# Attention stage start-up: order of the first loads, the mix-row store and the output-weight split across the SP, ACT and DVE queues

A Trainium2 kernel in raw Bass, reviewed for correctness before it was run.

## The reference

~~~python
import numpy as np
import jax
import jax.numpy as jnp
def _softmax(x, axis=-1):
    return jax.nn.softmax(x, axis=axis)
def _gelu(x):
    return jax.nn.gelu(x, approximate=True)
def _silu(x):
    return jax.nn.silu(x)
def _sigmoid(x):
    return jax.nn.sigmoid(x)
def _layernorm(x, axis=-1, eps=1e-05):
    m = jnp.mean(x, axis=axis, keepdims=True)
    v = jnp.var(x, axis=axis, keepdims=True)
    return (x - m) / jnp.sqrt(v + eps)
def _scatter_add(tgt, idx, src, axis=0):
    return tgt.at[idx].add(src)
def _segment_sum(src, seg, n):
    return jax.ops.segment_sum(src, seg, n)
kernel_name = 'mk_gps_d1_gnn_r8_6fa1f9'
def setup_inputs(seed: int=0):
    np.random.seed(seed)
    _w = jnp.asarray
    def _rec_inputs():
        import jax
        import jax.numpy as jnp
        _gk = jax.random.key(seed)
        x = -0.0002117 + 1 * jax.random.normal(jax.random.fold_in(_gk, 1), (6250, 512), jnp.float32)
        _s = jax.random.randint(jax.random.fold_in(_gk, 2), (50000,), 0, 6250, jnp.int32)
        _d = jax.random.randint(jax.random.fold_in(_gk, 3), (50000,), 0, 6250, jnp.int32)
        _loop = jnp.arange(6250, dtype=jnp.int32)
        src = jnp.concatenate([_s, _d, _loop])
        dst = jnp.concatenate([_d, _s, _loop])
        _o = jnp.argsort(dst, stable=True)
        src = src[_o]
        dst = dst[_o]
        edge_attr_64 = 0.000189758 + 1.00013 * jax.random.normal(jax.random.fold_in(_gk, 12), (106250, 64), jnp.float32)
        return (x, src, dst, edge_attr_64)
    x, src, dst, edge_attr_64 = _rec_inputs()
    def _L0_gnn_setup():
        import jax, jax.numpy as jnp
        import numpy as np
        N_NODES = 6250
        N_EDGES = 100000
        NODE_IN = 512
        EDGE_IN = 64
        HID = 1024
        key = jax.random.key(seed)
        ks = jax.random.split(key, 6)
        x = jax.random.normal(ks[0], (N_NODES, NODE_IN), dtype=jnp.float32)
        edge_index = jax.random.randint(ks[1], (2, N_EDGES), 0, N_NODES, dtype=jnp.int64)
        edge_attr = jax.random.normal(ks[2], (N_EDGES, EDGE_IN), dtype=jnp.float32)
        u = jnp.zeros((1, 16), dtype=jnp.float32)
        batch = jnp.zeros((N_NODES,), dtype=jnp.int64)
        s1 = 1.0 / np.sqrt(NODE_IN + EDGE_IN)
        s2 = 1.0 / np.sqrt(HID)
        W1 = jax.random.normal(ks[3], (NODE_IN + EDGE_IN, HID), dtype=jnp.float32) * s1
        b1 = jnp.zeros((HID,), dtype=jnp.float32)
        W2 = jax.random.normal(ks[4], (HID, NODE_IN), dtype=jnp.float32) * s2
        b2 = jnp.zeros((NODE_IN,), dtype=jnp.float32)
        return {'x': x, 'edge_index': edge_index, 'edge_attr': edge_attr, 'u': u, 'batch': batch, 'W1': W1, 'b1': b1, 'W2': W2, 'b2': b2}
    _L0_gnn_all = _L0_gnn_setup()
    _L0_gnn_in = {k: v for k, v in _L0_gnn_all.items() if k in ('u', 'W1', 'b1', 'W2', 'b2')}
    del _L0_gnn_all
    def _L0_mix_setup():
        import jax, jax.numpy as jnp
        import numpy as np
        key = jax.random.key(seed)
        k1, k2, k3 = jax.random.split(key, 3)
        B, S, E = (4, 512, 512)
        x = jax.random.normal(k1, (B, S, E), dtype=jnp.float32)
        lim_qkv = float(np.sqrt(6.0 / (E + 3 * E)))
        W_qkv = jax.random.uniform(k2, (3 * E, E), minval=-lim_qkv, maxval=lim_qkv, dtype=jnp.float32)
        b_qkv = jnp.zeros((3 * E,), dtype=jnp.float32)
        lim_out = float(np.sqrt(6.0 / (E + E)))
        W_out = jax.random.uniform(k3, (E, E), minval=-lim_out, maxval=lim_out, dtype=jnp.float32)
        b_out = jnp.zeros((E,), dtype=jnp.float32)
        return {'x': x, 'W_qkv': W_qkv, 'b_qkv': b_qkv, 'W_out': W_out, 'b_out': b_out}
    _L0_mix_all = _L0_mix_setup()
    _L0_mix_in = {k: v for k, v in _L0_mix_all.items() if k in ('W_qkv', 'b_qkv', 'W_out', 'b_out')}
    del _L0_mix_all
    def _L0_ffn_setup():
        import jax, jax.numpy as jnp
        import numpy as np
        B, S, D, E, O = (1024, 256, 512, 16, 512)
        key = jax.random.key(seed)
        k_x, k_wg, k_bg, k_we, k_be = jax.random.split(key, 5)
        scale_g = 1.0 / np.sqrt(D)
        scale_e = 1.0 / np.sqrt(D)
        return {'x': jax.random.normal(k_x, (B, S, D), dtype=jnp.float32), 'Wg': jax.random.uniform(k_wg, (D, E), jnp.float32, -scale_g, scale_g), 'bg': jax.random.uniform(k_bg, (E,), jnp.float32, -scale_g, scale_g), 'We': jax.random.uniform(k_we, (E, D, O), jnp.float32, -scale_e, scale_e), 'be': jax.random.uniform(k_be, (E, O), jnp.float32, -scale_e, scale_e)}
    _L0_ffn_all = _L0_ffn_setup()
    _L0_ffn_in = {k: v for k, v in _L0_ffn_all.items() if k in ('Wg', 'bg', 'We', 'be')}
    del _L0_ffn_all
    return {'x': x, 'src': src, 'dst': dst, 'edge_attr_64': edge_attr_64, 'L0_gnn_u': _L0_gnn_in['u'], 'L0_gnn_W1': _L0_gnn_in['W1'], 'L0_gnn_b1': _L0_gnn_in['b1'], 'L0_gnn_W2': _L0_gnn_in['W2'], 'L0_gnn_b2': _L0_gnn_in['b2'], 'L0_mix_W_qkv': _L0_mix_in['W_qkv'], 'L0_mix_b_qkv': _L0_mix_in['b_qkv'], 'L0_mix_W_out': _L0_mix_in['W_out'], 'L0_mix_b_out': _L0_mix_in['b_out'], 'L0_ffn_Wg': _L0_ffn_in['Wg'], 'L0_ffn_bg': _L0_ffn_in['bg'], 'L0_ffn_We': _L0_ffn_in['We'], 'L0_ffn_be': _L0_ffn_in['be']}
def reference(x, src, dst, edge_attr_64, L0_gnn_u, L0_gnn_W1, L0_gnn_b1, L0_gnn_W2, L0_gnn_b2, L0_mix_W_qkv, L0_mix_b_qkv, L0_mix_W_out, L0_mix_b_out, L0_ffn_Wg, L0_ffn_bg, L0_ffn_We, L0_ffn_be):
    import jax
    import jax.numpy as jnp
    def _L0_gnn_ref(x, edge_index, edge_attr, u, batch, W1, b1, W2, b2):
        import jax, jax.numpy as jnp
        import numpy as np
        N_NODES = 6250
        N_EDGES = 100000
        NODE_IN = 512
        EDGE_IN = 64
        HID = 1024
        col = edge_index[1]
        summed = jax.ops.segment_sum(edge_attr, col, num_segments=x.shape[0])
        count = jax.ops.segment_sum(jnp.ones((edge_attr.shape[0],), dtype=x.dtype), col, num_segments=x.shape[0])
        agg = summed / jnp.maximum(count, 1.0)[:, None]
        h = jnp.concatenate([x, agg], axis=-1)
        h = jax.nn.relu(h @ W1 + b1)
        return x + h @ W2 + b2
    def _L0_mix_ref(x, W_qkv, b_qkv, W_out, b_out):
        import jax, jax.numpy as jnp
        import numpy as np
        B, S, E = x.shape
        H = 8
        D = E // H
        qkv = x @ W_qkv.T + b_qkv
        qkv = qkv.reshape(B, S, H, 3 * D)
        q, k, v = jnp.split(qkv, 3, axis=-1)
        q = jax.nn.sigmoid(q)
        k = jax.nn.sigmoid(k)
        i = jnp.sum(q * jnp.sum(k, axis=1, keepdims=True), axis=3, keepdims=True)
        o = jnp.sum(k * jnp.sum(q, axis=1, keepdims=True), axis=3, keepdims=True)
        i_hat = jnp.sum(q * jnp.sum(k / o, axis=1, keepdims=True), axis=3, keepdims=True)
        o_hat = jnp.sum(k * jnp.sum(q / i, axis=1, keepdims=True), axis=3, keepdims=True)
        vw = v * jax.nn.softmax(o_hat, axis=1)
        kv = jnp.einsum('bshd,bshe->bsde', k, vw)
        r = jnp.einsum('bshd,bsde->bshe', q / i, kv) * jax.nn.sigmoid(i_hat)
        values = r.reshape(B, S, E)
        return values @ W_out.T + b_out
    def _L0_ffn_ref(x, Wg, bg, We, be):
        import jax, jax.numpy as jnp
        import numpy as np
        B, S, D, E, O = (1024, 256, 512, 16, 512)
        scores = jax.nn.softmax(jnp.mean(x, axis=1) @ Wg + bg, axis=-1)
        idx = jnp.argmax(scores, axis=-1)
        gate = jnp.take_along_axis(scores, idx[:, None], axis=-1)
        W_sel = We[idx]
        b_sel = be[idx]
        y = jnp.einsum('bsd,bdo->bso', x, W_sel) + b_sel[:, None, :]
        return gate[:, :, None] * y
    edge_index = jnp.stack([src, dst])
    batch0 = jnp.zeros((6250,), jnp.int32)
    xn = _layernorm(x, axis=-1)
    x = x + _L0_gnn_ref(xn, edge_index, edge_attr_64, L0_gnn_u, batch0, L0_gnn_W1, L0_gnn_b1, L0_gnn_W2, L0_gnn_b2) + _L0_mix_ref(xn[None], L0_mix_W_qkv, L0_mix_b_qkv, L0_mix_W_out, L0_mix_b_out)[0]
    x = x + _L0_ffn_ref(_layernorm(x, axis=-1)[None], L0_ffn_Wg, L0_ffn_bg, L0_ffn_We, L0_ffn_be)[0]
    return x
_drawn_inputs = setup_inputs
def setup_inputs(seed=0):
    import zlib
    import numpy as np
    out = dict(_drawn_inputs(seed))
    spreads = {'L0_gnn_u': (0.0, 0.1),
     'L0_gnn_b1': (0.0, 0.1),
     'L0_gnn_b2': (0.0, 0.1),
     'L0_mix_b_qkv': (0.0, 2.0),
     'L0_mix_b_out': (0.0, 0.1)}
    factors = {'L0_mix_W_qkv': 200.0,
     'L0_mix_W_out': 200.0,
     'L0_ffn_Wg': 28.439,
     'L0_ffn_bg': 200.0,
     'L0_ffn_be': 8.0}
    for name, (base, spread) in spreads.items():
        noise = np.random.default_rng([zlib.crc32(name.encode()), seed]).standard_normal(out[name].shape)
        drawn = base * np.exp(spread * noise) if base else spread * noise
        out[name] = jnp.asarray(drawn.astype(out[name].dtype))
    for name, factor in factors.items():
        out[name] = (out[name] * factor).astype(out[name].dtype)
    return out
~~~

## The kernel before

This version passed the check below.

Parts that the change does not touch are left out, as marked.

~~~python
from contextlib import ExitStack
import concourse.bass as bass
from concourse import mybir
ALU = mybir.AluOpType
ACT = mybir.ActivationFunctionType
AX = mybir.AxisListType
F32 = mybir.dt.float32
F32R = mybir.dt.float32r
I32 = mybir.dt.int32
I16 = mybir.dt.int16
P = 128
TOKENS = 6250
DIM = 512
HEADS = 8
HDIM = DIM // HEADS
EDGES = 106250
EDIM = 64
HID = 1024
EXPERTS = 16
CH = DIM // P
QK = 2 * CH
JH = HID // P
BT = 512
HALF = BT // 2
FULL = TOKENS // BT
TAIL = TOKENS - FULL * BT
NB = FULL + 1
GT = P // HEADS
EPS = 1e-5
ROWS = 32
NG = FULL * CH + 1
MIX_PARTS = ((0, 8), (8, FULL * CH), (FULL * CH, NG))
TABLES = 6
TROWS = 6400
ECOLS = EDIM + 1
BATCH = 8
SLOTS = 4
LEAD = 3
KEPT = 9
WHOLE = EDGES // (BATCH * P)
LEFT = [((EDGES - WHOLE * BATCH * P) // P, P), (1, EDGES % P)]
NBATCH = WHOLE + len(LEFT)
TILES = WHOLE * BATCH + sum(m for m, rows in LEFT)
# ... lines 44 to 66 left out
EARLY = 3
SHARE_A = [5, 5, 4, 5, 4, 5, 4, 4, 5, 4, 4, 4, 1]
SHARE_B = [1, 1, 1, 1, 1, 1, 1, 1, 1, 1, 1, 1, 0]
SHARE_C = [1, 0, 0, 1, 0, 0, 1, 0, 0, 1, 0, 0, 0]
SHARE_D = [3, 3, 2, 3, 2, 3, 2, 3, 2, 3, 2, 3, 1]
ZEROED_FROM = 5
# ... lines 73 to 98 left out
class Edges:
    def __init__(self, ctx, nc, c, p_sum):
        self.c, self.p_sum = c, p_sum
        self.sums, self.row = c.edge_sums, c.edge_row
        def sb(what, shape, dt=F32):
            return [ctx.enter_context(nc.sbuf_tensor(f"edge_{what}{k}", shape, dt)) for k in range(SLOTS)]
        def sem(what):
            return c.whole.enter_context(nc.semaphore(f"edge_{what}"))
# ... lines 107 to 113 left out
        self.sel = [ctx.enter_context(nc.sbuf_tensor(f"edge_sel{k}", [P, 4, P], F32)) for k in range(2)]
# ... lines 115 to 122 left out
        self.sums_free = sem("sums_free")
    def load(self, sp, g, k):
        if isinstance(g, int) and g >= NBATCH:
            return
# ... lines 127 to 238 left out
class Weights:
    def __init__(self, c, items):
# ... lines 241 to 246 left out
        c.weights_split += len(items)
    def load(self, sp, first=0, last=None):
        for (src, raw, hi, lo), loaded in list(zip(self.items, self.loaded))[first:last]:
            sp.dma_start(raw, src).then_inc(loaded, 16)
    def split_hi(self, act, first=0, last=None):
        for i, (src, raw, hi, lo) in list(enumerate(self.items))[first:last]:
            act.wait_ge(self.loaded[i], self.landed[i])
            act.activation(hi, raw, ACT.Copy).then_inc(self.hi_ready, 1)
    def split_lo(self, dve, first=0, last=None):
        for i, (src, raw, hi, lo) in list(enumerate(self.items))[first:last]:
            dve.wait_ge(self.hi_ready, self.split + i + 1)
            dve.tensor_tensor(lo, raw, hi.bitcast(F32), ALU.subtract).then_inc(self.lo_ready, 1)
    def wait(self, eng, count=None):
        eng.wait_ge(self.lo_ready, self.split + (count or len(self.items)))
def products(pe, out, left, right, first=True, last=True):
# ... lines 262 to 268 left out
class Norm:
    def __init__(self, ctx, sem_ctx, nc, c, name, banks):
        def sb(what, shape, dt=F32):
            return ctx.enter_context(nc.sbuf_tensor(f"{name}_{what}", shape, dt))
        def sem(what):
            return sem_ctx.enter_context(nc.semaphore(f"{name}_{what}"))
# ... lines 275 to 279 left out
        with nc.sbuf_tensor(f"{name}_early", [P, 2 * CH * BT], F32) as self.early:
# ... lines 281 to 295 left out
        self.split = [sem("split")]
    def load(self, sp, b, k, n):
        if n == BT:
            sp.dma_start(self.x[k][:, :, :], self.c.x[bass.ds(b * BT, n), :].rearrange("(s p) d -> p s d", p=P)
# ... lines 300 to 346 left out
    def views(self, k, n, s):
        r = subtiles(n)[s]
        bank = self.banks[s % len(self.banks)][:, :].rearrange("p (c t) -> p c t", c=CH)[:, :, 0:r]
        return bank, self.hi[k][:, :, s * P:s * P + r], self.lo[k][:, :, s * P:s * P + r]
    def split_hi(self, act, b, k, n, s):
        act.wait_ge(self.turned, b * CH + (s + 1))
        bank, hi, lo = self.views(k, n, s)
        act.activation(hi, bank, ACT.Copy).then_inc(self.hi_ready, 1)
    def split_lo(self, dve, b, k, n, s):
        dve.wait_ge(self.hi_ready, b * CH + (s + 1))
        bank, hi, lo = self.views(k, n, s)
# ... lines 358 to 373 left out
def constants_stage(nc, c):
    with ExitStack() as ctx:
        sel_f = ctx.enter_context(nc.sbuf_tensor("sel_f", [ROWS, QK, P], F32))
        spare_i = ctx.enter_context(nc.sbuf_tensor("spare_i", [P, 1], I32))
        feat_i = ctx.enter_context(nc.sbuf_tensor("feat_i", [P, CH], I32))
        EACH = EDGES // P
        dst_i = ctx.enter_context(nc.sbuf_tensor("dst_i", [P, EACH + EDGES % P], I32))
        dst_h = ctx.enter_context(nc.sbuf_tensor("dst_h", [P, EACH + EDGES % P], I16))
        expert_i = ctx.enter_context(nc.sbuf_tensor("expert_i", [1, EXPERTS], I32))
        filled, converted, biases_in = [
            c.whole.enter_context(nc.semaphore(name)) for name in ("filled", "converted", "biases_in")]
# ... lines 385 to 428 left out
def project_stage(nc, c, edges):
    me = Shared()
    share = Share(EARLY, SHARE_A)
    with ExitStack() as ctx:
        def sb(what, shape, dt=F32):
            return ctx.enter_context(nc.sbuf_tensor(f"pr_{what}", shape, dt))
        def bank(what):
            return ctx.enter_context(nc.psum_tensor(f"pr_{what}", [P, BT], F32))
        def sem(what):
            return c.whole.enter_context(nc.semaphore(f"pr_{what}"))
        W3 = 3 * DIM
        RING = 4
        PAIR = 2 * BT
# ... lines 442 to 468 left out
    OUTS = QK + JH
# ... lines 470 to 484 left out
    def sp_program(sp):
# ... lines 486 to 504 left out
        zero_table(sp, 5)
        edges.load(sp, SLOTS, 0)
        edges.load(sp, SLOTS + 1, 1)
        def body(b, k, n, after):
            batches = spread(share.batches(b), 4)
            for i in range(4):
                for batch in batches.get(i, []):
                    edges.load_ahead(sp, *batch)
                if i == 0 and later_size(b, 2):
                    sp.wait_ge(norm.xn_ready, b * CH + CH)
                    sp.sem_inc(c.passed, 1)
                    norm.load(sp, b + 2, k, later_size(b, 2))
                if i == 0:
                    sp.wait_ge(v_bank_free, b * CH + (2 + len(subtiles(n))))
# ... lines 519 to 541 left out
    def pe_program(pe):
# ... lines 543 to 548 left out
        for q in range(2):
            edges.sum_tile(pe, 2, 2, q)
        weights.wait(pe, 2)
        def body(b, k, n, after):
            pe.wait_ge(norm.split[0], b * CH + len(subtiles(n)))
            quads = quad_at(b, k)
            for g, (kind, i) in enumerate(groups(n)):
                if kind == "v":
                    r = subtiles(n)[i]
# ... lines 558 to 561 left out
                else:
                    e = i if kind == "qk" else QK + i
                    hi, lo = (w_hi, w_lo) if kind == "qk" else (w1_hi, w1_lo)
                    if e == QK:
                        weights.wait(pe, 4)
                    pe.wait_ge(out_free, b * OUTS + e + 1)
                    cut = slice(i * P, (i + 1) * P)
# ... lines 569 to 575 left out
    def act_program(act):
# ... lines 577 to 581 left out
        for s in range(CH):
            norm.split_hi(act, 0, 0, BT, s)
        for q in range(2):
            edges.keep(act, 2, 2, q)
        weights.split_hi(act, 0, 2)
        act.sem_inc(out_free, 2)
        def body(b, k, n, after):
            quads = quad_at(b, k)
            for g, (kind, i) in enumerate(groups(n)):
                if kind != "v":
                    e = i if kind == "qk" else QK + i
# ... lines 593 to 607 left out
                if b == 0 and g == 3:
                    weights.split_hi(act, 2, 4)
                if after and g == 4:
                    norm.deviation(act, b + 1, after)
                if after and 7 <= g < 7 + len(subtiles(after)):
                    if g == 7:
                        act.wait_ge(weights.lo_ready, 4)
                        act.wait_ge(out_mm, b * OUTS + 1)
                    norm.split_hi(act, b + 1, 1 - k, after, g - 7)
        all_blocks(act, 2, body)
    def dve_program(dve):
# ... lines 619 to 630 left out
        dve.memset(c.sums[:, :], 0.0).then_inc(added, 1)
        weights.split_lo(dve, 0, 2)
        dve.wait_ge(bias_v_in, 16)
        def body(b, k, n, after):
            quads = quad_at(b, k)
            for g, (kind, i) in enumerate(groups(n)):
                if b == 0 and g == 0:
                    for quad in quads.get(0, []):
# ... lines 639 to 654 left out
                if b == 0 and g in (5, 6):
                    weights.split_lo(dve, g - 3, g - 2)
                if after and 6 <= g < 6 + len(subtiles(after)):
                    norm.normalise(dve, b + 1, 1 - k, after, g - 6)
                    if g == 6:
                        norm.keep_scales(dve, b + 1, after)
                if after and 7 <= g < 7 + len(subtiles(after)):
                    norm.split_lo(dve, b + 1, 1 - k, after, g - 7)
                if kind == "h" and i == 4:
                    dve.wait_ge(out_free, b * OUTS + (2 + QK))
# ... lines 665 to 715 left out
def norms_stage(nc, c, edges, before):
# ... lines 717 to 719 left out
    with ExitStack() as ctx:
        def sb(what, shape, dt=F32):
            return ctx.enter_context(nc.sbuf_tensor(f"nm_{what}", shape, dt))
        def bank(what):
            return ctx.enter_context(nc.psum_tensor(f"nm_{what}", [P, BT], F32))
        def sem(what):
            return c.whole.enter_context(nc.semaphore(f"nm_{what}"))
        U = 3
        WIDE = 3
# ... lines 729 to 740 left out
    def sp_program(sp):
        before.over(sp)
        def load(b):
            if b >= U:
                sp.wait_ge(taken, (b - U) * QK + CH)
# ... lines 746 to 749 left out
        for b in range(U):
            load(b)
        for b in range(NB):
            for batch in share.batches(b):
                edges.load_ahead(sp, *batch)
            if b + U < NB:
                load(b + U)
    def pe_program(pe):
        before.over(pe)
# ... lines 759 to 767 left out
        def turn(b):
            pe.wait_ge(io_kept, b + 1)
            if b:
                pe.wait_ge(inverted, b)
            for s, w in enumerate(subtiles(sizes[b])):
                mm = pe.transpose(t_bank[0:w, s * P:(s + 1) * P], io[b % 2][:, s * P:s * P + w], c.ident[:, :])
            mm.then_inc(turned, 1)
        def turn_back(b):
            pe.wait_ge(r_split, b + 1)
            if b:
                pe.wait_ge(r_ready, b)
            for s, w in enumerate(subtiles(sizes[b])):
                mm = pe.transpose(r_bank[0:ROWS, s * P:s * P + w],
                                  turned_r[b % 2][0:w, s, :, :].rearrange("p j m -> p (j m)").bitcast(F32),
# ... lines 782 to 881 left out
def scale_stage(nc, c, edges, before):
# ... lines 883 to 885 left out
    with ExitStack() as ctx:
        def sb(what, shape, dt=F32):
            return ctx.enter_context(nc.sbuf_tensor(f"sc_{what}", shape, dt))
        def bank(what):
            return ctx.enter_context(nc.psum_tensor(f"sc_{what}", [P, BT], F32))
        def sem(what):
            return c.whole.enter_context(nc.semaphore(f"sc_{what}"))
        U = 3
        PAIRS = HEADS * HEADS
# ... lines 895 to 907 left out
        EACH = EDGES // P
        need_of, need_by, need_f = sb("need_of", [P, 1]), sb("need_by", [P, NB]), sb("need_f", [NB, 1])
        c.mix_ready = sem("mix_ready")
        me.io_mm = io_mm
    def heads_of(t, side):
# ... lines 913 to 915 left out
    def sp_program(sp):
        before.over(sp)
        def load(b):
            if b >= U:
                sp.wait_ge(io_mm, b - U + 1)
            load_halves(sp, c, q[b % U], 0, b).then_inc(q_in[b % U], 16)
        for b in range(U):
            load(b)
        for b in range(NB):
            for batch in share.batches(b):
                edges.load_ahead(sp, *batch)
            if b + U < NB:
                load(b + U)
    def pe_program(pe):
        before.over(pe)
# ... lines 931 to 938 left out
        def turn(b):
            pe.wait_ge(io_kept, b + 1)
            if b >= 2:
                pe.wait_ge(noted, b - 1)
            for s, w in enumerate(subtiles(sizes[b])):
                mm = pe.transpose(t_bank[b % 2][0:w, s * P:(s + 1) * P], io[b % 2][:, s * P:s * P + w], c.ident[:, :])
            mm.then_inc(turned, 1)
# ... lines 946 to 977 left out
    def dve_program(dve):
# ... lines 979 to 1028 left out
        dve.wait_ge(end_dve, 8)
        for i, (g0, g1) in enumerate(MIX_PARTS):
            dve.tensor_tensor(c.mix_sb[:, g0:g1, :].rearrange("p g (a h) -> p g a h", a=HEADS),
                              weight[:, g0:g1, :].unsqueeze(3).to_broadcast([P, g1 - g0, HEADS, HEADS]),
                              gate[:, g0:g1, :].unsqueeze(2).to_broadcast([P, g1 - g0, HEADS, HEADS]), ALU.mult
                              ).then_inc(c.mix_ready, 1)
    def over(eng):
        eng.wait_ge(end_dve, 7)
    me.sp, me.pe, me.act, me.dve, me.over, me.last = sp_program, pe_program, act_program, dve_program, over, share.last
    return me
def attend_stage(nc, c, edges, before):
# ... lines 1040 to 1043 left out
    with ExitStack() as ctx:
        def sb(what, shape, dt=F32):
            return ctx.enter_context(nc.sbuf_tensor(f"at_{what}", shape, dt))
        def bank(what):
            return ctx.enter_context(nc.psum_tensor(f"at_{what}", [P, BT], F32))
        def sem(what):
            return c.whole.enter_context(nc.semaphore(f"at_{what}"))
        GROUPS = BT // GT
        STEPS = 4
        NEAR = P // 2
# ... lines 1054 to 1068 left out
        x.append(sb("x1", [P, CH, DIM]))
        mix = [c.mix0, sb("mix1", [P, GROUPS, P])]
        q.append(sb("q1", [P, HEADS, BT // 2]))
        kk.append(sb("k1", [P, HEADS, BT // 2]))
# ... lines 1073 to 1078 left out
        acc = [bank(f"acc{k}") for k in range(2)]
        weights = Weights(c, [(c.w_out.rearrange("(j p) d -> p j d", p=P), x[1][:, :, :],
                                             wo_hi[:, :, :], wo_lo[:, :, :])])
        bias_in, prepared = sem("bias_in"), sem("prepared")
        mix_stored = [sem(f"mix_stored{i}") for i in range(len(MIX_PARTS))]
        mix_in, qk_in, v_in, x_in = [[sem(f"{what}_in{k}") for k in range(2)] for what in ("mix", "qk", "v", "x")]
        kt_ready, scored, near_ready, mixed = sem("kt_ready"), sem("scored"), sem("near_ready"), sem("mixed")
        hi_or_mix, r_ready = sem("hi_or_mix"), sem("r_ready")
# ... lines 1087 to 1099 left out
    def mix_part(b):
        return [i for i, (g0, g1) in enumerate(MIX_PARTS) if g0 <= b * CH < g1][0]
    def load_first_mix(eng, first):
        eng.wait_ge(mix_stored[mix_part(0)], 16)
        for t in range(first, GT, 2):
            eng.dma_start(mix[0][t * HEADS:(t + 1) * HEADS, :, t * HEADS:(t + 1) * HEADS],
                          c.mix[t:t + (GROUPS - 1) * GT + 1:GT, :].rearrange("g (a h) -> a g h", a=HEADS)
                          ).then_inc(mix_in[0], 16)
    def mix_parts_of(b):
        full, left = sizes[b] // GT, sizes[b] % GT * HEADS
        return [(P, 0, full)] + ([(left, full, full + 1)] if left else [])
    def load_factors(sp, b):
        sp.wait_ge(mix_stored[mix_part(b)], 16)
        if b >= 3:
            sp.wait_ge(hi_or_mix, spread_at(b - 2))
        rows = c.mix.rearrange("t (a h) -> (t a) h", a=HEADS)
        for m, g0, g1 in mix_parts_of(b):
            at = (b * GROUPS + g0) * P
            sp.dma_start(factors[b % 2][0:m, g0:g1, :],
                         rows[at:at + (g1 - g0 - 1) * P + m, :].rearrange("(g p) h -> p g h", p=m)
                         ).then_inc(mix_in[b % 2], 16)
    def factors_landed(b):
# ... lines 1122 to 1126 left out
    EARLY_FREE = 11
    FIRST = 4
    def quads_at(b):
        return spread(share.quads(b)[FIRST if b == 0 else 0:], 6)
    def sp_program(sp):
        def load_qk(b):
            for half, r in enumerate([BT // 2, BT // 2] if b < FULL else [TAIL]):
                for side, dst in enumerate((q[b % 2], kk[b % 2])):
                    rows = slice(half * HDIM, (half + 1) * HDIM)
                    if r == HALF:
# ... lines 1137 to 1143 left out
        def load_v(b):
            rows = c.v.rearrange("t (h e) -> (t h) e", h=HEADS)
            full = sizes[b] // GT
            sp.dma_start(v[b % 2][:, 0:full, :], rows[b * BT * HEADS:b * BT * HEADS + full * P, :]
                         .rearrange("(g p) e -> p g e", p=P)).then_inc(v_in[b % 2], 16)
            left = sizes[b] % GT * HEADS
            if left:
                at = b * BT * HEADS + full * P
                sp.dma_start(v[b % 2][0:left, full, :], rows[at:at + left, :]).then_inc(v_in[b % 2], 16)
        def load_x(b):
            n = sizes[b]
            if n == BT:
                sp.dma_start(x[b % 2][:, :, :], c.x[block_at(b), :].rearrange("(s p) d -> p s d", p=P)
                             ).then_inc(x_in[b % 2], 16)
            else:
                sp.dma_start(x[b % 2][0:n, 0, :], c.x[block_at(b), :]).then_inc(x_in[b % 2], 16)
        sp.wait_ge(before.io_mm, EARLY_FREE)
        load_qk(0)
        weights.load(sp)
        load_v(0)
        sp.dma_start(bias[:, :], c.b2.partition_broadcast(P)).then_inc(bias_in, 16)
        sp.dma_start(bias_out[:, :], c.b_out.partition_broadcast(P)).then_inc(bias_in, 16)
        for i, (g0, g1) in enumerate(MIX_PARTS):
            sp.wait_ge(c.mix_ready, i + 1)
            if (g1 - 1) * P < TOKENS - P:
                sp.dma_start(c.mix[g0 * P:g1 * P, :].rearrange("(s p) f -> p s f", p=P), c.mix_sb[:, g0:g1, :]
                             ).then_inc(mix_stored[i], 16)
            else:
                sp.dma_start(c.mix[g0 * P:TOKENS, :], c.mix_sb[0:TOKENS - g0 * P, g0, :]).then_inc(mix_stored[i], 16)
            if i == 0:
                load_first_mix(sp, 0)
        before.over(sp)
        load_qk(1)
        load_x(0)
        weights.wait(sp)
        def store(b):
            n = sizes[b]
            sp.wait_ge(acc_free, b * CH + len(subtiles(n)))
            if n == BT:
                sp.dma_start(c.base[block_at(b), :].rearrange("(s p) d -> p s d", p=P), done[b % 2][:, :, :]
                             ).then_inc(stored[b % 2], 16)
            else:
                sp.dma_start(c.base[block_at(b), :], done[b % 2][0:n, 0, :]).then_inc(stored[b % 2], 16)
        for b in range(NB):
            batches = share.batches(b)
            for batch in batches[:1]:
                edges.load_ahead(sp, *batch)
            if b + 1 < NB:
                if b:
                    sp.wait_ge(scored, b * STEPS)
                    load_qk(b + 1)
                    sp.wait_ge(mixed, b * STEPS)
                load_v(b + 1)
                for ahead in [1, 2] if b == 0 else [b + 2]:
                    if ahead < NB:
                        load_factors(sp, ahead)
            if b:
                store(b - 1)
            for batch in batches[1:2]:
                edges.load_ahead(sp, *batch)
            if b + 1 < NB:
                if b:
                    sp.wait_ge(rest_ready, b * CH)
                load_x(b + 1)
            for batch in batches[2:]:
                edges.load_ahead(sp, *batch)
        me.preload(sp)
        store(NB - 1)
    def pe_program(pe):
        def scores(b, step):
            n, u = sizes[b], step // 2
            if step % 2 == 0:
                pe.wait_ge(kt_ready, b * 2 + (u + 1))
            if b * STEPS + step:
                pe.wait_ge(near_ready, b * STEPS + step)
            both = [groups(n, step, half) for half in range(2)]
            for j in range(len(both[0])):
                for half in range(2):
                    if j < len(both[half]):
                        t, w = both[half][j]
                        rows = slice(half * HDIM, (half + 1) * HDIM)
                        mm = pe.matmul(s_bank[half][0:w * HEADS, j * P:j * P + w * HEADS],
# ... lines 1226 to 1264 left out
        for b in range(NB):
# ... lines 1266 to 1273 left out
            if sizes[b] == BT:
# ... lines 1275 to 1282 left out
                if b == 0:
                    weights.wait(pe)
                output(b, 0)
                output(b, 1)
# ... lines 1287 to 1292 left out
    def act_program(act):
# ... lines 1294 to 1306 left out
            bank = r_bank[i % 2][:, :].rearrange("p (c t) -> p c t", c=CH)[:, :, 0:r]
            act.activation(r_hi[i % 2][:, :, 0:r], bank, ACT.Copy).then_inc(hi_or_mix, 1)
        def keep(quads, at):
            for quad in quads.get(at, []):
                edges.keep(act, *quad)
        def spread_mix(b, quarter):
            if quarter == 0:
                act.wait_ge(mix_in[b % 2], factors_landed(b))
                act.wait_ge(near_ready, (b - 1) * STEPS)
            if b == 1 and quarter == 0:
                act.wait_ge(prepared, 1)
            for m, g0, g1 in mix_parts_of(b):
                for t in range(quarter * 4, quarter * 4 + 4):
                    op = act.activation(mix[b % 2][0:m, g0:g1, t * HEADS:(t + 1) * HEADS],
                                        factors[b % 2][0:m, g0:g1, :], ACT.Copy, scale=own[0:m, t:t + 1])
            if quarter == 3:
                op.then_inc(hi_or_mix, 1)
        by_token(0, 0)
        weights.split_hi(act)
        by_token(0, 1)
        for quad in share.quads(0)[:2]:
            edges.keep(act, *quad)
        load_first_mix(act, 1)
        for quad in share.quads(0)[2:FIRST]:
            edges.keep(act, *quad)
        for b in range(NB):
            quads = quads_at(b)
            if sizes[b] == BT:
                keep(quads, 0)
                split_r(b, 0)
                split_r(b, 1)
                spread_mix(b + 1, 0)
                keep(quads, 1)
                spread_mix(b + 1, 1)
                keep(quads, 2)
                spread_mix(b + 1, 2)
                by_token(b + 1, 0)
                spread_mix(b + 1, 3)
                keep(quads, 3)
                if b + 1 < FULL:
                    by_token(b + 1, 1)
                split_r(b, 2)
                split_r(b, 3)
                keep(quads, 4)
# ... lines 1351 to 1355 left out
    def dve_program(dve):
        def neighbours(b, step):
# ... lines 1358 to 1365 left out
            for half in range(2):
# ... lines 1367 to 1369 left out
                if whole:
                    op = dve.tensor_tensor(near[step % 2][half][:, 0:whole, :],
                                           s_bank[half][:, 0:whole * P].rearrange("p (j f) -> p j f", f=P),
                                           mix[b % 2][:, at:at + whole, :], ALU.mult)
                if whole < len(gs):
                    m = gs[-1][1] * HEADS
                    op = dve.tensor_tensor(near[step % 2][half][0:m, whole, 0:m],
                                           s_bank[half][0:m, whole * P:whole * P + m],
                                           mix[b % 2][0:m, at + whole, 0:m], ALU.mult)
            op.then_inc(near_ready, 1)
        def split_r(b, i):
# ... lines 1381 to 1395 left out
        def finish(b, i):
# ... lines 1397 to 1400 left out
            if i == 0 and b == 0:
                for part in mix_stored:
                    dve.wait_ge(part, 16)
            dve.wait_ge(acc_mm, b * CH + (i + 1))
            dve.wait_ge(rest_ready, b * CH + (i + 1))
            dve.scalar_tensor_tensor(out=done[b % 2][0:r, s, :], in0=acc[i % 2][0:r, :],
                                     scalar=c.shift[0:r, b * CH + s:b * CH + s + 1], in1=rest[i % 2][0:r, :],
                                     op0=ALU.add, op1=ALU.add).then_inc(acc_free, 1)
        def select(quads, at):
            for quad in quads.get(at, []):
                edges.select(dve, *quad)
        def rows(quads, at):
            for quad in quads.get(at, []):
                edges.rows(dve, *quad)
        before.over(dve)
        for quad in share.quads(0)[:FIRST]:
            edges.select(dve, *quad)
            edges.rows(dve, *quad)
        neighbours(0, 0)
        weights.split_lo(dve)
        dve.tensor_reduce(own[:, :], c.ident[:, :].rearrange("p (t h) -> p t h", h=HEADS), AX.X, ALU.add
                          ).then_inc(prepared, 1)
        dve.wait_ge(bias_in, 32)
        dve.tensor_tensor(bias[:, :], bias[:, :], bias_out[:, :], ALU.add).then_inc(prepared, 1)
        dve.wait_ge(prepared, 2)
        for b in range(NB):
            quads = quads_at(b)
            if b == 0:
                select(quads, 0)
            neighbours(b, 1)
            if b:
                residual(b - 1, 2)
                residual(b - 1, 3)
            select(quads, 1)
            rows(quads, 0)
            if b:
                finish(b - 1, 2)
            if sizes[b] == BT:
                select(quads, 2)
                if b:
                    finish(b - 1, 3)
                residual(b, 0)
                residual(b, 1)
                neighbours(b, 2)
                select(quads, 3)
                split_r(b, 0)
                split_r(b, 1)
                neighbours(b, 3)
                rows(quads, 1)
                rows(quads, 2)
                select(quads, 4)
                rows(quads, 3)
                neighbours(b + 1, 0)
                select(quads, 5)
                finish(b, 0)
                split_r(b, 2)
                finish(b, 1)
                split_r(b, 3)
                rows(quads, 4)
                select(quads_at(b + 1), 0)
                rows(quads, 5)
            else:
                rows(quads, 1)
# ... lines 1464 to 1476 left out
def front_stages(nc, c):
    with ExitStack() as ctx:
        edges = Edges(ctx, nc, c, [ctx.enter_context(nc.psum_tensor(f"edge_sum{q}", [P, BT], F32)) for q in range(2)])
# ... lines 1480 to 1482 left out
        def sb(what, shape):
            return ctx.enter_context(nc.sbuf_tensor(what, shape, F32))
        c.mix0 = sb("mix0", [P, BT // GT, P])
        c.done = sb("done", [P, 2 * CH * DIM])
        c.mix_sb = c.done[:, 0:NG * HEADS * HEADS].rearrange("p (g f) -> p g f", g=NG)
        with nc.sbuf_tensor("gate", [P, NG, HEADS], F32) as c.gate, \
                nc.sbuf_tensor("weight", [P, NG, HEADS], F32) as c.weight, \
                nc.sbuf_tensor("total_inv", [P, HEADS], F32) as c.total_inv, \
                nc.sbuf_tensor("inverse", [P, NG, 2 * HEADS], F32) as c.inverse, \
                nc.sbuf_tensor("kept", [P, CH * TOKENS], F32) as c.kept:
# ... lines 1493 to 1496 left out
def gnn_stage(nc, c, edges, before):
    me = Shared()
    sizes = [BT] * FULL + [TAIL]
    with ExitStack() as ctx:
        def sb(what, shape, dt=F32):
            return ctx.enter_context(nc.sbuf_tensor(f"gn_{what}", shape, dt))
        def bank(what):
            return ctx.enter_context(nc.psum_tensor(f"gn_{what}", [P, BT], F32))
        def sem(what):
            return c.whole.enter_context(nc.semaphore(f"gn_{what}"))
        AHEAD = 2
        HIDS = 4
        BANKS = 3
        SLOTS_OF = ((0, 1, 2), (3, 4, 5), (6, 7))
        AGGS = 3
# ... lines 1512 to 1525 left out
        PAIRS = 6
# ... lines 1527 to 1536 left out
        with nc.sbuf_tensor("gn_raw", [P, HID + JH * DIM], F32) as raw:
            pass
        h_hi1, h_lo1 = sb("h_hi1", [P, JH, BT], F32R), sb("h_lo1", [P, JH, BT], F32R)
        h_hi, h_lo = [h_hi0, h_hi1], [h_lo0, h_lo1]
        weights = Weights(c, [
            (c.w1[DIM:DIM + EDIM, :], raw[at:at + EDIM, 0:HID], w1_hi[at:at + EDIM, :], w1_lo[at:at + EDIM, :])
            for at in (0, EDIM)]
# ... lines 1544 to 1557 left out
    WHOLE_BLOCKS = FULL * CH
    def preload(sp):
        sp.wait_ge(before.mixed, FULL * before.STEPS)
        weights.load(sp)
    def sp_program(sp):
        def load_pre(b, p):
# ... lines 1564 to 1637 left out
    def pe_program(pe):
        def turn_agg(b, n):
            pe.wait_ge(agg_step, b * 4 + 4)
            if b:
                pe.wait_ge(agg_ready, b)
            for s, r in enumerate(subtiles(n)):
                mm = pe.transpose(agg_bank[:, s * P:s * P + r],
                                  agg_mean[0:r, s, :, :].rearrange("p a e -> p (a e)"), c.ident[0:r, 0:r])
# ... lines 1646 to 1669 left out
        turn_agg(0, BT)
        weights.wait(pe, 2)
        for j in range(BANKS):
            hidden(0, 0, BT, j)
        for j in range(JH):
            if j + BANKS < JH:
                hidden(0, 0, BT, j + BANKS)
            if j == 0:
                weights.wait(pe, 4)
                pe.wait_ge(x1_ready, 1)
            pe.wait_ge(h_ready, j + 1 + HIDS)
# ... lines 1681 to 1699 left out
    def act_program(act):
# ... lines 1701 to 1726 left out
        act.wait_ge(before.rest_ready, WHOLE_BLOCKS)
        weights.split_hi(act)
        agg_high(0, 0, BT)
        for j in range(JH):
# ... lines 1731 to 1749 left out
    def dve_program(dve):
# ... lines 1751 to 1816 left out
        dve.wait_ge(before.mixed, FULL * before.STEPS)
        weights.split_lo(dve, 0, 2)
        before.over(dve)
        weights.split_lo(dve, 2, 4)
        add_tables(0, BT)
        divide_sums(0, BT)
# ... lines 1823 to 1832 left out
        def body(b, k, n, after):
            ns = len(subtiles(n))
            ahead = later_size(b, 3)
            for s in range(CH):
                if s < ns:
# ... lines 1838 to 1843 left out
                if s < ns:
                    second_half(b, n, s)
                for i, j in enumerate(js):
                    low(b + 1, 1 - k, after, j)
                    if i + 2 < len(js):
# ... lines 1849 to 1856 left out
                if 1 <= s < ns:
                    add_part(b, s - 1)
            if ahead:
                add_tables(b + 3, ahead)
                divide_sums(b + 3, ahead)
            if not after:
                add_part(b, ns - 1)
# ... lines 1864 to 1869 left out
def expert_stage(nc, c, before):
    me = Shared()
    with ExitStack() as ctx:
        def sb(what, shape, dt=F32):
            return ctx.enter_context(nc.sbuf_tensor(f"ex_{what}", shape, dt))
        def bank(what):
            return ctx.enter_context(nc.psum_tensor(f"ex_{what}", [P, BT], F32))
        def sem(what):
            return c.whole.enter_context(nc.semaphore(f"ex_{what}"))
        U = 4
        BANKS = 4
# ... lines 1881 to 1962 left out
    def pe_program(pe):
# ... lines 1964 to 1971 left out
        def body(b, k, n, after):
            pe.wait_ge(xT_ready, b + 1)
            for s, r in enumerate(subtiles(n)):
                cut = slice(s * P, s * P + r)
                if b or s:
# ... lines 1977 to 1984 left out
    def act_program(act):
# ... lines 1986 to 1995 left out
        high(1, 1, BT)
        def ahead(b, k, n, after):
            if later_size(b, 2):
                act.wait_ge(y_mm, b * CH)
                high(b + 2, (k + 2) % U, later_size(b, 2))
        all_blocks(act, U, ahead)
    def dve_program(dve):
        def step(op):
# ... lines 2004 to 2043 left out
        def body(b, k, n, after):
            dve.wait_ge(rows_in[k], before.rows_landed[k] + landed(b, k, U))
            for s, r in enumerate(subtiles(n)):
                at = b * CH + (s + 1)
                dve.wait_ge(y_mm, at)
# ... lines 2049 to 2060 left out
def kernel_body(nc, c):
    with ExitStack() as ctx, ExitStack() as c.whole:
        def sb(what, shape, dt=F32):
            return ctx.enter_context(nc.sbuf_tensor(what, shape, dt))
        c.indirect = [ctx.enter_context(nc.semaphore(f"indirect{t}")) for t in range(TABLES)]
        c.passed = ctx.enter_context(nc.semaphore("passed"))
# ... lines 2067 to 2073 left out
        c.h_pre = nc.dram_tensor("h_pre_T", [HID, TOKENS], F32, kind="Internal").ap()
        c.mix = nc.dram_tensor("mix_rows", [TOKENS, HEADS * HEADS], F32, kind="Internal").ap()
        c.dst16 = nc.dram_tensor("dst16", [EDGES], I16, kind="Internal").ap()
        c.base = nc.dram_tensor("base_rows", [TOKENS, DIM], F32, kind="Internal").ap()
        c.qk = nc.dram_tensor("qk_halves", [2, 2 * FULL + 1, P, CH, HALF], F32, kind="Internal").ap()
# ... lines 2079 to 2081 left out
        c.gate_in = ctx.enter_context(nc.semaphore("gate_in"))
# ... lines 2083 to 2087 left out
        c.weights_loaded = [ctx.enter_context(nc.semaphore(f"weights_loaded{i}")) for i in range(4)]
        c.weights_hi = ctx.enter_context(nc.semaphore("weights_hi"))
        c.weights_lo = ctx.enter_context(nc.semaphore("weights_lo"))
        c.weights_uses, c.weights_split = [0] * 4, 0
        with ExitStack() as early:
            def sb2(what, shape, dt=F32):
                return early.enter_context(nc.sbuf_tensor(what, shape, dt))
# ... lines 2095 to 2146 left out
def build(nc, shapes):
    c = Shared()
    def given(name):
        shape, dtype = shapes[name]
        return nc.dram_tensor(f"in_{name}", shape, dtype, kind="ExternalInput").ap()
# ... lines 2152 to 2157 left out
    c.out = nc.dram_tensor("out", (TOKENS, DIM), F32, kind="ExternalOutput").ap()
    c.v = nc.dram_tensor("v_rows", [TOKENS, DIM], F32, kind="Internal").ap()
    c.qk = nc.dram_tensor("qk_T", [2 * DIM, TOKENS], F32, kind="Internal").ap()
    c.qk_scaled = nc.dram_tensor("qk_scaled_T", [2 * DIM, TOKENS], F32, kind="Internal").ap()
    c.x1 = nc.dram_tensor("x1_rows", [TOKENS, DIM], F32, kind="Internal").ap()
    c.x1n = nc.dram_tensor("x1n_T", [DIM, TOKENS], F32, kind="Internal").ap()
    c.table = [nc.dram_tensor(f"table{t}", [TROWS, ECOLS], F32, kind="Internal").ap() for t in range(TABLES)]
# ... lines 2165 to 2175 left out
~~~

## The change

The change shortens the start of the attention stage by getting the operands of block 0 in first. ACT stores the first part of the mix rows as soon as DVE has produced it. SP then fetches the mix and the residual rows ahead of the output weights, and the factors of block 1 after them. The weight split moves later on ACT and DVE, just ahead of the first output product, and SP waits for it only where `load_x(1)` reuses the staging buffer.

~~~diff
--- before.py
+++ after.py
@@ -1158,25 +1158,24 @@
             else:
                 sp.dma_start(x[b % 2][0:n, 0, :], c.x[block_at(b), :]).then_inc(x_in[b % 2], 16)
         sp.wait_ge(before.io_mm, EARLY_FREE)
         load_qk(0)
-        weights.load(sp)
         load_v(0)
+        load_first_mix(sp, 0)
+        load_x(0)
         sp.dma_start(bias[:, :], c.b2.partition_broadcast(P)).then_inc(bias_in, 16)
         sp.dma_start(bias_out[:, :], c.b_out.partition_broadcast(P)).then_inc(bias_in, 16)
-        for i, (g0, g1) in enumerate(MIX_PARTS):
+        weights.load(sp)
+        load_factors(sp, 1)
+        for i, (g0, g1) in list(enumerate(MIX_PARTS))[1:]:
             sp.wait_ge(c.mix_ready, i + 1)
             if (g1 - 1) * P < TOKENS - P:
                 sp.dma_start(c.mix[g0 * P:g1 * P, :].rearrange("(s p) f -> p s f", p=P), c.mix_sb[:, g0:g1, :]
                              ).then_inc(mix_stored[i], 16)
             else:
                 sp.dma_start(c.mix[g0 * P:TOKENS, :], c.mix_sb[0:TOKENS - g0 * P, g0, :]).then_inc(mix_stored[i], 16)
-            if i == 0:
-                load_first_mix(sp, 0)
         before.over(sp)
         load_qk(1)
-        load_x(0)
-        weights.wait(sp)
         def store(b):
             n = sizes[b]
             sp.wait_ge(acc_free, b * CH + len(subtiles(n)))
             if n == BT:
@@ -1193,18 +1192,19 @@
                     sp.wait_ge(scored, b * STEPS)
                     load_qk(b + 1)
                     sp.wait_ge(mixed, b * STEPS)
                 load_v(b + 1)
-                for ahead in [1, 2] if b == 0 else [b + 2]:
-                    if ahead < NB:
-                        load_factors(sp, ahead)
+                if b + 2 < NB:
+                    load_factors(sp, b + 2)
             if b:
                 store(b - 1)
             for batch in batches[1:2]:
                 edges.load_ahead(sp, *batch)
             if b + 1 < NB:
                 if b:
                     sp.wait_ge(rest_ready, b * CH)
+                else:
+                    weights.wait(sp)
                 load_x(b + 1)
             for batch in batches[2:]:
                 edges.load_ahead(sp, *batch)
         me.preload(sp)
@@ -1321,15 +1321,18 @@
                                         factors[b % 2][0:m, g0:g1, :], ACT.Copy, scale=own[0:m, t:t + 1])
             if quarter == 3:
                 op.then_inc(hi_or_mix, 1)
         by_token(0, 0)
-        weights.split_hi(act)
+        act.wait_ge(c.mix_ready, 1)
+        act.dma_start(c.mix[0:MIX_PARTS[0][1] * P, :].rearrange("(s p) f -> p s f", p=P),
+                      c.mix_sb[:, 0:MIX_PARTS[0][1], :]).then_inc(mix_stored[0], 16)
         by_token(0, 1)
         for quad in share.quads(0)[:2]:
             edges.keep(act, *quad)
         load_first_mix(act, 1)
         for quad in share.quads(0)[2:FIRST]:
             edges.keep(act, *quad)
+        weights.split_hi(act)
         for b in range(NB):
             quads = quads_at(b)
             if sizes[b] == BT:
                 keep(quads, 0)
@@ -1416,9 +1419,8 @@
         for quad in share.quads(0)[:FIRST]:
             edges.select(dve, *quad)
             edges.rows(dve, *quad)
         neighbours(0, 0)
-        weights.split_lo(dve)
         dve.tensor_reduce(own[:, :], c.ident[:, :].rearrange("p (t h) -> p t h", h=HEADS), AX.X, ALU.add
                           ).then_inc(prepared, 1)
         dve.wait_ge(bias_in, 32)
         dve.tensor_tensor(bias[:, :], bias[:, :], bias_out[:, :], ALU.add).then_inc(prepared, 1)
@@ -1441,8 +1443,10 @@
                     finish(b - 1, 3)
                 residual(b, 0)
                 residual(b, 1)
                 neighbours(b, 2)
+                if b == 0:
+                    weights.split_lo(dve)
                 select(quads, 3)
                 split_r(b, 0)
                 split_r(b, 1)
                 neighbours(b, 3)
~~~

## The check

The check is the build for the chip, then a run in the instruction-level simulator with its race detector on. The run must end, and the outputs must be finite and agree with the reference within bounds. The ways it can end:

A. it passes
B. a data race: two accesses to the same memory (SBUF, PSUM or DRAM) that nothing orders, a PSUM bank conflict among them
C. a semaphore race: a wait that different increments can meet, or an increment or clear that is not ordered with a wait and can change what the wait sees
D. deadlock or hang: instructions wait on each other for ever, whether the build finds the cycle, the simulator stops, or the run times out
E. NaN or inf turns up in an output or on the way
F. wrong values: finite, but they differ from the reference by more than the check allows
G. a read of memory that was never written or still holds another tile's data, or an access out of bounds
H. the build refuses the kernel: no space, an operand or instruction that the hardware rules do not allow, or a check of the builder such as low-precision accumulation
I. the chip stops the program with an error

## The review, before the run

**Staging buffer `x[1]`.** `weights.load(sp)` writes it, ACT `split_hi` and DVE `split_lo` read it, and `load_x(1)` overwrites it. The new `else: weights.wait(sp)` stands directly before `load_x(1)`, so this reuse is ordered.

**Deadlock.**
- SP's `load_first_mix(sp, 0)` waits for `mix_stored[0]`. ACT issues that store after `by_token(0, 0)` and `mix_ready >= 1`. `by_token` needs `load_qk(0)`, which SP has already issued, and `mix_ready` comes from the previous stage's DVE tail.
- PE's `weights.wait(pe)` precedes `output(0, 0)`, which needs `split_r(0, 0)`. DVE now runs `split_lo` after `neighbours(0, 2)` and before `split_r(0, 0)`, so no cycle appears.
- While SP waits for the split, DVE needs only edge batches loaded earlier (`LEAD = 3`).

**DRAM mix rows.** Blocks 0 and 1 use groups 0 to 7, which is exactly `MIX_PARTS[0]`. `load_factors(sp, 1)` waits for `mix_stored[0]`, and `load_factors(sp, 2)` waits for `mix_stored[1]`. `finish` still waits for all three stores before it writes `done`. These are safe.

**Early `load_x(0)` and `load_factors(sp, 1)`.** Both now run after `mix_ready >= 1` only, where previously all three parts were ready. DVE may still be reading `weight` and `gate` for parts 1 and 2. If `x[0]` or `factors[1]` lies over those tensors, this is a data race. The allocation lines are not shown, so this stays open. The `before.over` condition itself holds transitively, because DVE waits for `end_dve >= 8` before the first `mix_ready`.

**Semaphore `mix_in[0]`: the place that deserves the least trust.**
- The first mix uses 16 DMAs on it: 8 from SP (even `t`) and 8 from ACT (odd `t`), 256 in all. The consumer is `neighbours(0, 0)` on DVE; its wait lies in lines left out, but it needs all 256.
- `load_factors(sp, 2)` also increments `mix_in[b % 2]`, which is `mix_in[0]`, by 16. Its only guard is `mix_stored[1]`, since the `hi_or_mix` wait starts at `b >= 3`.
- In the old code SP ran `weights.wait(sp)` before the block loop. DVE ran `weights.split_lo(dve)` right after `neighbours(0, 0)`. The wait that protected `x[1]` therefore also placed the factor load of block 2 after DVE had passed its `mix_in[0]` wait.
- The new code removes both halves of that. SP's wait now comes after `load_factors(sp, b + 2)` in trip 0, and `split_lo` moves to a later point on DVE.
- Nothing else on SP closes the gap. The path is: stores of parts 1 and 2, `before.over(sp)`, `load_qk(1)`, one `load_ahead`, `load_v(1)`, `load_factors(sp, 2)`. The `load_ahead` should need only a slot from an earlier batch.
- ACT issues its 8 odd loads only after `by_token(0, 1)` and two `edges.keep` calls, on another queue. So 8·16 from SP, 16 from the factors and 7·16 from ACT also make 256. DVE can then multiply by a `mix[0]` with one odd token still missing.
- The Trainium skill ("DMA: Bandwidth & Descriptors") warns of this: transfers in flight that share a semaphore can fill each other's count. Here a wait can be met by different sets of increments.

**Other semaphores.** `mix_in[1]` gets only `load_factors(1)` before its consumer, and `load_factors(3)` waits for `hi_or_mix`. `v_in[1]`, `x_in[0]` and `bias_in` (32) keep their counts. `mix_stored[0]` still gets one increment of 16.

**Numerics, shapes and build.** The arithmetic, operand shapes and allocations are unchanged. The ACT store has the same form as the SP store it replaces.

Chances: A 0.14, B 0.17, C 0.62, D 0.03, E 0.01, F 0.01, G 0.01, H 0.01, I 0.00.

Forecast: C

## The result

The version failed with a semaphore race.

~~~text
SemaphoreRace: SP (I-1002) increments semaphore 192:at_mix_in0 from 256 to 272 and is not ordered after DVE (I-17670)'s wait for it >= 256, which can be met by SP (I-972) (incremented it to 16), SP (I-973) (incremented it to 32), SP (I-974) (incremented it to 48), SP (I-975) (incremented it to 64), Activation (I-13476) (incremented it to 80), SP (I-976) (incremented it to 96), Activation (I-13477) (incremented it to 112), SP (I-977) (incremented it to 128), Activation (I-13478) (incremented it to 144), SP (I-978) (incremented it to 160), Activation (I-13479) (incremented it to 176), SP (I-979) (incremented it to 192), Activation (I-13480) (incremented it to 208), Activation (I-13481) (incremented it to 224), Activation (I-13482) (incremented it to 240), Activation (I-13483) (incremented it to 256) and also by SP (I-973) (incremented it to 32), SP (I-974) (incremented it to 48), SP (I-975) (incremented it to 64), Activation (I-13476) (incremented it to 80), SP (I-976) (incremented it to 96), Activation (I-13477) (incremented it to 112), SP (I-977) (incremented it to 128), Activation (I-13478) (incremented it to 144), SP (I-978) (incremented it to 160), Activation (I-13479) (incremented it to 176), SP (I-979) (incremented it to 192), Activation (I-13480) (incremented it to 208), Ac [cut]
~~~

## The repair

A later version passed the same check. Against the failing version:

~~~diff
--- before.py
+++ after.py
@@ -1188,18 +1188,20 @@
             for batch in batches[:1]:
                 edges.load_ahead(sp, *batch)
             if b + 1 < NB:
                 if b:
                     sp.wait_ge(scored, b * STEPS)
                     load_qk(b + 1)
                     sp.wait_ge(mixed, b * STEPS)
                 load_v(b + 1)
                 if b + 2 < NB:
+                    if b == 0:
+                        sp.wait_ge(near_ready, 1)
                     load_factors(sp, b + 2)
             if b:
                 store(b - 1)
             for batch in batches[1:2]:
                 edges.load_ahead(sp, *batch)
             if b + 1 < NB:
                 if b:
                     sp.wait_ge(rest_ready, b * CH)
                 else:
~~~

## Why

The fault is a lost ordering on the semaphore `mix_in[0]`, printed by the tool as `192:at_mix_in0`.

Block 0's mix arrives as 16 separate DMAs. `load_first_mix(sp, 0)` steps `for t in range(first, GT, 2)` over the even tokens and `load_first_mix(act, 1)` over the odd ones. With `GT = 16` that is 8 DMAs from each engine, each with `.then_inc(mix_in[0], 16)`, so 256 in all. The message lists the same: SP I-972 to I-979 and Activation I-13476 to I-13483, against a DVE wait for at least 256.

The same semaphore serves the factors of block 2, because `load_factors` ends in `.then_inc(mix_in[b % 2], 16)`. Block 2 is a full block, so `mix_parts_of(2)` gives one DMA and one increment of 16. In SP's program order the call for block 2 in loop trip `b == 0` is the first use of `mix_in[0]` after the eight first-mix loads. It is therefore the increment "from 256 to 272", SP I-1002.

Before the change, SP ran `weights.wait(sp)` ahead of the block loop. That wait needs `lo_ready`, which DVE raises in `weights.split_lo(dve)`. DVE reached that line only after `neighbours(0, 0)`, the consumer of block 0's mix. A wait meant for the staging buffer `x[1]` thus also held the block 2 factors behind DVE's 256 wait.

The change moved SP's wait to the `else:` branch in front of `load_x(b + 1)`, which stands after `load_factors(sp, b + 2)`. What still guards the factor load is `mix_stored[mix_part(2)]` (part 1) and the waits earlier on SP. The `hi_or_mix` wait starts only at `b >= 3`. None of these follows DVE's wait.

Sixteen of the seventeen increments now also make 256. In the reported run all sixteen first-mix DMAs came first. The tool objects because I-1002 is not ordered after the wait. Its second list starts at I-973 and so leaves out I-972; the end is cut, but I-1002 is the increment that would fill that place.

Moving `split_lo` later on DVE did not open the gap, since a later increment on DVE is still behind the wait. The move of SP's wait did. Moving `load_factors(sp, 1)` earlier concerns `mix_in[1]`. The ACT store and the earlier `load_x(0)` touch other semaphores.

The repair adds, for `b == 0` only, `sp.wait_ge(near_ready, 1)` just before `load_factors(sp, b + 2)`. DVE raises `near_ready` at the end of `neighbours` (`op.then_inc(near_ready, 1)`), and the first such call is `neighbours(0, 0)`. When SP passes, DVE has finished the multiply that needed all 256. The 272 can then come only after the wait, so this is a true ordering and a cure. The added condition and wait are the whole repair, and that version passed.

The body of `neighbours` is only partly printed, so the place of DVE's wait inside it is inferred. That the first `near_ready` increment comes after the wait is supported by the repaired version passing. Putting `weights.wait(sp)` back before the loop would again hold the factor load behind DVE's wait (not run; whether DVE would then reach its later `split_lo` without edge batches that SP loads inside the loop is not shown). A separate semaphore for the block 2 factors would remove the sharing (not run).

## On a chip

It could do harm: if the block 2 factors land before the last first-mix DMA, DVE can multiply scores by a `mix[0]` with entries still missing, giving wrong values with no error. This rests on the code and on the Trainium skill ("DMA: Bandwidth & Descriptors"), which states that transfers in flight on one semaphore can fill each other's count. How likely that timing is on a chip is not shown.

## The review in hindsight

The review forecast C and found the right semaphore. The deciding step was to count every user of `mix_in[0]`: 16 first-mix DMAs make 256, and `load_factors(sp, 2)` adds 16 to the same semaphore. It then asked what on SP still came after DVE's wait, and saw that the old `weights.wait(sp)` had done that work unannounced.

One step is inexact. "The new code removes both halves of that" counts the later `split_lo` as part of the loss. A later `lo_ready` increment on DVE is still behind `neighbours(0, 0)`, so only the new place of SP's wait matters.

The case that the review worked out, "one odd token" missing, is not the only one. The tool's second list leaves out I-972, one of SP's own even-token loads.

The suspicion that the early `load_x(0)` and `load_factors(sp, 1)` overlap `weight` or `gate` was left open for want of the allocation lines. The repaired version keeps both moves and passed, so no race was found there.

## What to carry to other kernels

Before moving a wait, list everything that follows it on that engine, since it may order more than the buffer it was written for. For each semaphore that several DMAs share, add up all increments that can be in flight at one wait; if a subset that includes a later load and leaves out an earlier one can reach the threshold, give that load an order after the wait, a semaphore of its own, or a wait that counts it too. A wait on a semaphore that the consumer raises once it is done, such as `near_ready` here, can give that order; check that the increment stands after the consumer's wait and that no other increment can meet the new wait.
